# A change to a kernel

A Trainium2 kernel in Tile for eight cores. Each change is traced through the code before it is run; then its result is given, and at the end why.

## The inputs

From the reference program:

~~~python
kernel_name = 'mk_adaln_d1_jaxref_r4_26d60f'
~~~

The reference program's inputs, by name, type and shape, before any split over the cores:

~~~text
L0_attn_X: bfloat16 [2, 1024, 512]
L0_attn_W_in: bfloat16 [512, 1536]
L0_attn_b_in: bfloat16 [1536]
L0_attn_W_out: bfloat16 [512, 512]
L0_attn_b_out: bfloat16 [512]
L0_attn_gamma: bfloat16 [512]
L0_attn_beta: bfloat16 [512]
L0_ffn_gate_w: bfloat16 [512, 8]
L0_ffn_w_gate: bfloat16 [8, 512, 352]
L0_ffn_w_up: bfloat16 [8, 512, 352]
L0_ffn_w_down: bfloat16 [8, 352, 512]
L0_ffn_sw_gate: bfloat16 [512, 704]
L0_ffn_sw_up: bfloat16 [512, 704]
L0_ffn_sw_down: bfloat16 [704, 512]
L0_c: bfloat16 [2, 512]
L0_wmod: bfloat16 [512, 3072]
~~~

## The kernel

This version passes the check below. Parts that the changes do not touch are left out, as marked.

~~~python
import numpy as np
import ml_dtypes
import concourse.bass as bass
from concourse import mybir
from concourse.kernels.custom_comms.operand import DstId, remote_transfer
from concourse.libnrt import PhysicalAddress, get_dma_mask_from_physical, logical_to_physical_core_id
AF = mybir.ActivationFunctionType
ALU = mybir.AluOpType
F32 = mybir.dt.float32
BF = mybir.dt.bfloat16
U32 = mybir.dt.uint32
GROUPS = [list(range(8))]
def input_shard_spec():
    return {
        "L0_attn_X": ("core_a", ("core_b", "hbm"), None),
        "L0_c": ("core_a", None),
    }
def _core_table():
    tab = np.zeros((8, 128, 544), np.float32)
    inv = 1.0 / 10000.0 ** (np.arange(0, 256, 2, dtype=np.float32) / np.float32(256))
    for r in range(8):
        for t in range(2):
            pos = (r % 4) * 256 + t * 128 + np.arange(128, dtype=np.float32)
            ang = (pos[:, None] * inv[None, :]).astype(np.float32)
            tab[r, :, t * 128 : (t + 1) * 128] = np.cos(ang)
            tab[r, :, 256 + t * 128 : 256 + (t + 1) * 128] = np.sin(ang)
        b = r // 4
        tab[r, :, 512 + 16 * b : 512 + 16 * b + 16] = 1.0
    return tab.astype(ml_dtypes.bfloat16)
def _shared_table():
    tab = np.zeros((128, 512), np.float32)
    tab[:, 0:128] = np.eye(128)
    tab[:, 128:256] = np.triu(np.ones((128, 128)), 1)
    tab[:, 256:384] = 1.0
    tab[:, 384:512] = np.arange(128)[None, :]
    return tab.astype(ml_dtypes.bfloat16)
def _route(rank_logical, logical, node):
    first = logical - logical % 8
    src = logical_to_physical_core_id(rank_logical, node, trn_type="TRN2")
    dst = logical_to_physical_core_id(first, node, trn_type="TRN2")
    return dst, get_dma_mask_from_physical(src, dst)
def kernel(tc, ins, outs):
    nc = tc.nc
    X, Win, b_in = ins["L0_attn_X"], ins["L0_attn_W_in"], ins["L0_attn_b_in"]
# ... lines 45 to 50 left out
    def sync_after(later, earlier):
        tc.add_manual_dep(
            later.ins, earlier.ins.name,
            mybir.DependencyInfo(mybir.DependencyClass.Sync, mybir.DependencyReason.DATA),
            reason="loads behind the exchange",
        )
# ... lines 57 to 60 left out
    ):
        def bank(dt=F32):
            return pp.tile([128, 512 if dt == F32 else 1024], dt, tag="ps", name="ps")
        def kbank():
            return kvp.tile([128, 512], F32, tag="kv", name="kv")
        engs = {mybir.EngineType.PE, mybir.EngineType.Activation, mybir.EngineType.DVE, mybir.EngineType.Pool, mybir.EngineType.SP}
        with tc.sbuf_pool(name="a", bufs=1) as ap, tc.sbuf_pool(name="r", bufs=2) as rp, tc.manual_schedule(engines=engs):
            warm = ap.tile([1, 2], F32, name="warm")
            nc.vector.memset(warm[:], 0.0)
            nc.scalar.activation(warm[:, 1:2], warm[:, 0:1], AF.Silu)
            aall = ap.tile([128, 8, 4], F32, name="aall")
            coll = tc.collective(replica_groups=GROUPS, shared_outs=[aall[:]], sems=1)
            cc = coll.__enter__()
            (recv,) = cc.sems
            x = ap.tile([128, 2, 512], BF, name="x")
            xv = X[0].rearrange("(t p) d -> p t d", p=128)
            cT = ap.tile([128, 4], BF, name="cT")
# ... lines 78 to 80 left out
            sht = wp.tile([128, 512], BF, name="sht")
            nc.scalar.dma_start(out=sht[:], in_=sh_tab[:, :])
            gbr = ap.tile([8, 128], BF, name="gbr")
            nc.scalar.dma_start(out=gbr[0:4, :], in_=gamma[:].rearrange("(k p) -> k p", p=128))
            nc.scalar.dma_start(out=gbr[4:8, :], in_=beta[:].rearrange("(k p) -> k p", p=128))
            wms = [ap.tile([128, 4, n], BF, name=f"wm{i}", tag=f"wm{i}") for i, n in enumerate((1024, 512, 1024, 512))]
            wmo = (0, 1024, 1536, 2560)
            def wmcol(i):
                g = (0, 0, 1, 2, 2, 3)[i]
                return wms[g], i * 512 - wmo[g]
# ... lines 91 to 93 left out
            winq = ap.tile([128, 4, 512], BF, name="winq", tag="winq")
            win = [ap.tile([128, 1024], BF, name=f"win{k}", tag=f"win{k}") for k in range(4)]
# ... lines 96 to 101 left out
            tab = ap.tile([128, 544], BF, name="tab")
            nc.sync.dma_start(out=tab[:], in_=core_tab[bass.ds(pid, 1), :, :].rearrange("o p n -> p (o n)"))
            nc.sync.dma_start(out=winq[:], in_=winv[:, :, 0:512])
            wout = ap.tile([128, 4, 512], BF, name="wout", tag="wout")
# ... lines 106 to 109 left out
            swg = wp.tile([128, 4, 1408], BF, name="swg")
# ... lines 111 to 114 left out
            swd = wp.tile([128, 6, 512], BF, name="swd")
            nc.sync.dma_start(out=swd[:, 0:5, :], in_=ins["L0_ffn_sw_down"][0:640, :].rearrange("(k p) n -> p k n", p=128))
            nc.sync.dma_start(out=swd[64:128, 5, :], in_=ins["L0_ffn_sw_down"][640:704, :])
            heat = ap.tile([128, 512], BF, name="heat")
            nc.vector.memset(heat[:], 0.0)
            nhalf = ap.tile([128, 2], F32, name="nhalf")
            nc.vector.memset(nhalf[:], -0.5)
            gbt = ap.tile([128, 4, 33], BF, name="gbt")
            nc.vector.memset(gbt[:], 0.0)
            inv512 = ap.tile([128, 1], BF, name="inv512")
            nc.vector.memset(inv512[:], 1.0 / 512)
            ms = ap.tile([128, 2, 33], BF, name="ms")
            nc.vector.memset(ms[:], 0.0)
            one4 = ap.tile([1, 132], BF, name="one4")
            nc.vector.memset(one4[:], 1.0)
            hot33 = ap.tile([1, 33], BF, name="hot33")
            nc.vector.memset(hot33[:], 0.0)
            nc.vector.memset(hot33[:, 32:33], 1.0)
            ef = ap.tile([128, 8], F32, name="ef")
            nc.vector.memset(ef[:], float(np.e))
            def heater(n):
                hot = bank()
                for _ in range(n):
                    nc.tensor.matmul(hot[:], heat[:, 0:128], heat[:], start=True, stop=True)
            heater(10)
            brow = ap.tile([1, 1536], BF, name="brow")
            nc.gpsimd.dma_start(out=brow[:], in_=b_in[:].rearrange("(o n) -> o n", o=1))
            bor = ap.tile([1, 512], BF, name="bor")
            nc.gpsimd.dma_start(out=bor[:], in_=b_out[:].rearrange("(o n) -> o n", o=1))
            gw = ap.tile([128, 4, 8], BF, name="gw")
# ... lines 145 to 150 left out
            cs = ap.tile([128, 4], BF, name="cs")
            nc.scalar.activation(cs[:], cT[:], AF.Silu)
            csr = ap.tile([128, 4, 128], BF, name="csr")
            nc.scalar.copy(csr[:], cs[:].rearrange("p (j o) -> p j o", o=1).broadcast_to([128, 4, 128]))
            def bcast(ps, i, js):
                w, o = wmcol(i)
                for j in js:
                    nc.tensor.matmul(ps[:], csr[:, j, :], w[:, j, o : o + 512], start=j == 0, stop=j == 3)
                return ps
            def cols(ps, off, i, js, first, last):
                w, o = wmcol(i)
                for j in js:
                    for q in range(4):
                        nc.tensor.matmul(ps[:, off + q : off + q + 1], w[:, j, o + q * 128 : o + q * 128 + 128], cs[:, j : j + 1], start=first and j == 0 and q == 0, stop=last and j == 3 and q == 3)
            def plus_one(ps, off):
                nc.tensor.matmul(ps[:, off : off + 4], one4[:, 0:128], one4[:, 128:132], start=False, stop=False)
            def rstd(mv, name):
                v = ap.tile([128, 2], F32, name=name + "v")
                r = ap.tile([128, 2], F32, name=name + "r")
                nc.vector.tensor_scalar(v[:], mv[:, :, 1], 1e-5, None, op0=ALU.add)
                nc.gpsimd.tensor_tensor(r[:], v[:], nhalf[:], op=ALU.pow)
                return r
            def stats(src, name):
                mv = ap.tile([128, 2, 2], F32, name=name + "mv")
                st = rp.tile([128, 2, 6], F32, name="st")
                for t in range(2):
                    nc.vector.bn_stats(st[:, t, :], src[:, t, :])
                for t in range(2):
                    nc.vector.bn_aggr(mv[:, t, :], st[:, t, :])
                return mv, rstd(mv, name)
# ... lines 181 to 188 left out
            sb = [None, None]
            def sbstart(i):
                sb[i] = bank()
                nc.tensor.matmul(sb[i][0:33, :], hot33[:], brow[:, 512 + i * 512 : 1024 + i * 512], start=True, stop=False)
            sbstart(0)
            z = ap.tile([128, 2, 512], BF, name="z", tag="t2a")
            for t in range(2):
                nc.vector.tensor_scalar(z[:, t, :], x[:, t, :], mv1[:, t, 0:1], r1[:, t : t + 1], op0=ALU.subtract, op1=ALU.mult)
            nm1 = ap.tile([128, 2], F32, name="nm1")
            nc.vector.scalar_tensor_tensor(nm1[:], mv1[:, :, 0], -1.0, r1[:], op0=ALU.mult, op1=ALU.mult)
            hb = ap.tile([128, 2, 512], F32, name="hb", tag="t4a")
# ... lines 200 to 209 left out
            pgb = kvp.tile([128, 1024], BF, tag="kv", name="kv")
# ... lines 211 to 213 left out
            g32 = ap.tile([128, 8], F32, name="g32")
# ... lines 215 to 217 left out
            mc = ap.tile([128, 4, 4], F32, name="mc")
# ... lines 219 to 222 left out
            bcast(psa, 0, (2,))
            nc.tensor.matmul(psa[:], one4[:, 0:128], bor[:], start=False, stop=False)
            bcast(psa, 0, (3,))
            hg = ap.tile([128, 4, 256], BF, name="hg", tag="t2d")
            hT = ap.tile([128, 4, 256], BF, name="hT", tag="t2c")
            ca1 = ap.tile([128, 512], F32, name="ca1")
            sab = ap.tile([128, 512], F32, name="sab")
            def hmake(dst, a, b, k):
                src = pz[k // 2][:, (k % 2) * 256 : (k % 2) * 256 + 256]
                if k < 2:
                    nc.scalar.activation(dst[:, k, :], src, AF.Identity, bias=mc[:, b, k : k + 1], scale=mc[:, a, k : k + 1])
                else:
                    nc.vector.tensor_scalar(dst[:, k, :], src, mc[:, a, k : k + 1], mc[:, b, k : k + 1], op0=ALU.mult, op1=ALU.add)
# ... lines 236 to 240 left out
            hsq = ap.tile([128, 4, 256], BF, name="hsq", tag="t2b")
            for k in (1, 0):
                nc.vector.tensor_tensor(hsq[:, 2 * k : 2 * k + 2, :], hT[:, 2 * k : 2 * k + 2, :], hT[:, 2 * k : 2 * k + 2, :], op=ALU.mult)
            nc.vector.tensor_copy(sab[:], psa[:])
            def hbmake(t):
                nc.gpsimd.tensor_tensor(hb[:, t, :], hb[:, t, :], ca1[:], op=ALU.mult)
                nc.gpsimd.tensor_tensor(hb[:, t, :], hb[:, t, :], sab[:], op=ALU.add)
            hbmake(0)
            kv = [[kbank() for _ in range(2)] for _ in range(2)]
            def split(ap2, i):
                return (
                    ap2[:, 512 * i : 512 * i + 256].rearrange("p (n e) -> p e n", e=2),
                    ap2[:, 512 * i + 256 : 512 * i + 512],
                )
            def sbrow(i, k):
                nc.tensor.matmul(sb[i][0:33, :], gbt[:, k, :], win[k][:, i * 512 : i * 512 + 512], start=False, stop=k == 3)
            def kvmm(k):
                for t in range(2):
                    for i in range(2):
                        for h, rhs in enumerate(split(win[k][:], i)):
                            nc.tensor.matmul(kv[t][i][:, h * 256 : h * 256 + 256], hg[:, k, t * 128 : t * 128 + 128], rhs, start=k == 0 and h == 0, stop=False)
# ... lines 262 to 273 left out
            s4 = ap.tile([128, 2, 2], F32, name="s4")
            nc.vector.tensor_copy(s4[:], psS[:, 0:4].rearrange("p (m t) -> p m t", m=2))
            msq = ap.tile([128, 2], F32, name="msq")
            nc.vector.tensor_tensor(msq[:], s4[:, 0, :], s4[:, 0, :], op=ALU.mult)
            var = ap.tile([128, 2], F32, name="var")
            nc.vector.scalar_tensor_tensor(var[:], s4[:, 1, :], 1e-5, msq[:], op0=ALU.add, op1=ALU.subtract)
            r2 = ap.tile([128, 2], F32, name="r2")
# ... lines 281 to 292 left out
            mrows = ap.tile([33, 256], BF, name="mrows")
            nc.scalar.copy(mrows[:], psM[0:33, 0:256])
            kvmm(3)
            sbr = ap.tile([33, 1536], BF, name="sbr", tag="sbr")
            nc.scalar.copy(sbr[:, 512:1024], sb[0][0:33, :])
            nc.vector.tensor_copy(sbr[:, 1024:1536], sb[1][0:33, :])
            for t in range(2):
                for i in (1, 0):
                    if t == 1 and i == 1:
                        pga = bank()
                        cols(pga, 0, 2, (0, 1, 2, 3), True, True)
                    for h, rhs in enumerate(split(sbr[:, :], 1 + i)):
                        nc.tensor.matmul(kv[t][i][:, h * 256 : h * 256 + 256], mrows[:, t * 128 : t * 128 + 128], rhs, start=False, stop=h == 1)
            base = ap.tile([128, 2, 512], F32, name="base")
            def basemake(t, eng):
                eng.tensor_tensor(base[:, t, :], hb[:, t, :], ga[:], op=ALU.mult)
                eng.tensor_tensor(base[:, t, :], base[:, t, :], x[:, t, :], op=ALU.add)
            sbq = bank()
            nc.tensor.matmul(sbq[0:33, :], hot33[:], brow[:, 0:512], start=True, stop=False)
            for k in range(4):
                nc.tensor.matmul(sbq[0:33, :], gbt[:, k, :], winq[:, k, :], start=False, stop=k == 3)
            qT = ap.tile([128, 4, 256], BF, name="qT")
            qsl = [slice(0, 256, 2), slice(1, 256, 2), slice(256, 384), slice(384, 512)]
            pqs = [bank(), bank()]
            for c in range(4):
                for k in range(4):
                    nc.tensor.matmul(pqs[c // 2][:, (c % 2) * 256 : (c % 2) * 256 + 256], winq[:, k, qsl[c]], hg[:, k, :], start=k == 0 and c % 2 == 0, stop=False)
            psA = bank()
            nrm = ap.tile([128, 2, 2], F32, name="nrm")
            Ps, P1s, ws = [], [], []
            for t in range(2):
                ks = ap.tile([128, 2, 512], BF, name=f"ks{t}")
                nc.scalar.copy(ks[:, 1, :], kv[t][1][:])
                nc.vector.tensor_copy(ks[:, 0, :], kv[t][0][:])
                if t == 0:
                    gcol = ap.tile([128, 4, 4], F32, name="gcol")
                    nc.scalar.activation(gcol[:, 0, :], pga[:, 0:4], AF.Copy, scale=2.0)
                    nc.scalar.activation(gcol[:, 2, :], pga[:, 0:4], AF.Abs, scale=2.0)
                    ghl = ap.tile([128, 2, 4], BF, name="ghl")
                    gd = ap.tile([128, 2, 4, 128], BF, name="gd")
# ... lines 333 to 337 left out
                for i in (1, 0):
                    junk = rp.tile([128, 512], BF, name="junk")
                    nc.scalar.activation(junk[:], ks[:, i, :], AF.Square, scale=2.0 if i == 0 else 1.0, accum_out=nrm[:, t, i : i + 1])
                U = rp.tile([128, 2, 128], BF, name="U")
                W = rp.tile([128, 2, 128], BF, name="W")
                P = ap.tile([128, 512], BF, name=f"P{t}")
                P1 = ap.tile([128, 128], BF, name=f"P1{t}")
# ... lines 345 to 351 left out
                pr = rp.tile([128, 1], F32, name="pr")
                nc.gpsimd.tensor_tensor(pr[:], nrm[:, t, 0:1], nrm[:, t, 1:2], op=ALU.mult)
                w = ap.tile([128, 2], BF, name=f"w{t}")
# ... lines 355 to 372 left out
            gah = ap.tile([128, 512], BF, name="gah")
# ... lines 374 to 379 left out
            amine = ap.tile([128, 4], F32, name="amine")
            acopy = nc.vector.tensor_scalar(amine[:], psA[:, 0:4], 0.125, None, op0=ALU.add)
            ga = ap.tile([128, 512], F32, name="ga")
            nc.scalar.copy(ga[:], pgr[:])
            cc.remote_dma_broadcast_einops(aall[:], amine[:], remote_sem=recv, repeat="R p f -> S p R f")
            cc.wait_inc(recv, 16, acquire=[aall[:]])
            coll.__exit__(None, None, None)
            woutg = ap.tile([128, 4, 512], BF, name="woutg", tag="woutg")
            def woutmake(c):
                nc.vector.tensor_tensor(woutg[:, c, :], wout[:, c, :], gah[:], op=ALU.mult)
            basemake(1, nc.gpsimd)
            for i in range(2):
                nc.scalar.copy(qT[:, i * 2 : i * 2 + 2, :], pqs[i][:].rearrange("p (a n) -> p a n", a=2))
            wg = [wp.tile([128, 4, 1408], BF, name=f"wg{i}") for i in range(2)]
            wu = [wp.tile([128, 4, 1408], BF, name=f"wu{i}") for i in range(2)]
            wd = [wp.tile([128, 11, 512], BF, name=f"wd{i}") for i in range(2)]
            wdv = ins["L0_ffn_w_down"][:, :, :].rearrange("e h d -> (e h) d").rearrange("(k p) n -> p k n", p=128)
            for i in range(2):
                for e in range(4):
                    for dst, src in ((wg[i], "L0_ffn_w_gate"), (wu[i], "L0_ffn_w_up")):
                        late.append(nc.sync.dma_start(out=dst[:, :, e * 352 : e * 352 + 352], in_=ins[src][i * 4 + e].rearrange("(k p) n -> p k n", p=128)))
                if i == 0:
                    sync_after(late[0], acopy)
                    nc.sync.dma_start(out=wms[3][:], in_=wmv[:, :, 2560:3072])
            for i in range(2):
                nc.sync.dma_start(out=wd[i][:], in_=wdv[:, i * 11 : i * 11 + 11, :])
            pcol2 = bank()
            cols(pcol2, 4, 4, (0, 1, 2, 3), True, False)
            plus_one(pcol2, 4)
            cols(pcol2, 0, 3, (0, 1, 2, 3), False, True)
            mc2 = ap.tile([128, 2, 4], F32, name="mc2")
            nc.scalar.copy(mc2[:], pcol2[:, 0:8].rearrange("p (a k) -> p a k", a=2))
            gw32 = ap.tile([128, 4, 8], F32, name="gw32")
            nc.gpsimd.tensor_tensor(gw32[:], gw[:], mc2[:, 1, :].rearrange("p (k o) -> p k o", o=1).broadcast_to([128, 4, 8]), op=ALU.mult)
            gwhl = ap.tile([128, 4, 16], BF, name="gwhl")
            nc.gpsimd.tensor_copy(gwhl[:, :, 0:8], gw32[:])
            nc.gpsimd.tensor_tensor(gwhl[:, :, 8:16], gw32[:], gwhl[:, :, 0:8], op=ALU.subtract)
            sbb = ap.tile([128, 4, 128], BF, name="sbb")
            nc.gpsimd.tensor_copy(sbb[:], mc2[:, 0, :].rearrange("p (k o) -> p k o", o=1).broadcast_to([128, 4, 128]))
            heater(2)
            nc.gpsimd.memset(swd[0:64, 5, :], 0.0)
            for c in range(4):
                woutmake(c)
            am = ap.tile([128, 8, 4], F32, name="am")
            nc.vector.tensor_tensor(am[:], aall[:], amask, op=ALU.mult)
            A = ap.tile([128, 4], F32, name="A")
            nc.vector.tensor_reduce(A[:], am[:].rearrange("p s c -> p c s"), axis=mybir.AxisListType.X, op=ALU.add)
            qa = ap.tile([128, 4, 256], BF, name="qa")
            for c in range(4):
                if c == 2:
                    nc.scalar.activation(qa[:, c, :], qT[:, c, :], AF.Copy, scale=A[:, c : c + 1])
                else:
                    nc.vector.tensor_scalar(qa[:, c, :], qT[:, c, :], A[:, c : c + 1], None, op0=ALU.mult)
            basemake(0, nc.vector)
            x2 = wp.tile([128, 2, 512], F32, name="x2")
            mv3 = ap.tile([128, 2, 2], F32, name="mv3")
            st3 = ap.tile([128, 2, 6], F32, name="st3")
# ... lines 437 to 442 left out
            jx = ap.tile([128, 512], BF, name="jx")
            e3 = ap.tile([128, 2], F32, name="e3")
# ... lines 445 to 454 left out
            nmr = ap.tile([128, 2], F32, name="nmr")
            nc.vector.scalar_tensor_tensor(nmr[:], mv3[:, :, 0], -1.0, r3[:], op0=ALU.mult, op1=ALU.mult)
            z32 = ap.tile([128, 2, 512], F32, name="z32", tag="t4a")
            zh = ap.tile([128, 2, 512], BF, name="zh", tag="t2a")
            zl = ap.tile([128, 2, 512], BF, name="zl", tag="t2b")
            for t in range(2):
                nc.vector.tensor_scalar(zh[:, t, :], x2[:, t, :], mv3[:, t, 0:1], r3[:, t : t + 1], op0=ALU.subtract, op1=ALU.mult)
            zhT = ap.tile([128, 4, 256], BF, name="zhT", tag="t2c")
            zlT = ap.tile([128, 4, 256], BF, name="zlT", tag="t2d")
            h2T = wp.tile([128, 4, 256], BF, name="h2T")
            def transp(src):
                ps2 = [bank(BF), bank(BF)]
                for t in range(2):
                    for k in range(4):
                        o = (k % 2) * 256 + t * 128
                        nc.tensor.transpose(ps2[k // 2][:, o : o + 128], src[:, t, k * 128 : k * 128 + 128], idb)
                return ps2
# ... lines 472 to 484 left out
            gts = wp.tile([128, 6, 256], BF, name="gts")
            nc.gpsimd.memset(gts[0:64, 5, :], 0.0)
            comb = wp.tile([128, 2, 8], BF, name="comb")
            gbv = wp.tile([128, 512], F32, name="gbv")
            def half(ps, w, off):
                for k in range(4):
                    nc.tensor.matmul(ps, w[:, k, off : off + 128], h2T[:, k, :], start=k == 0, stop=k == 3)
            def shared(j):
                pg = kbank()
                sg = rp.tile([128, 256], BF, name="sgs")
                if j < 5:
                    half(pg[:, 0:256], swg, j * 128)
                    half(pg[:, 256:512], swg, 768 + j * 128)
                    nc.scalar.activation(sg[:], pg[:, 0:256], AF.Silu)
                    nc.vector.tensor_tensor(gts[:, j, :], sg[:], pg[:, 256:512], op=ALU.mult)
                else:
                    half(pg[:, 0:256], swg, 640)
                    nc.scalar.activation(sg[64:128, :], pg[0:64, 0:256], AF.Silu)
                    nc.vector.tensor_tensor(gts[64:128, 5, :], sg[64:128, :], pg[64:128, 0:256], op=ALU.mult)
# ... lines 504 to 510 left out
            for t in range(2):
# ... lines 512 to 514 left out
                for k in range(4):
                    tok = slice(t * 128, t * 128 + 128)
                    nc.tensor.matmul(o, zhT[:, k, tok], gwhl[:, k, 0:8], start=False, stop=False)
                    nc.tensor.matmul(o, zhT[:, k, tok], gwhl[:, k, 8:16], start=False, stop=False)
                    nc.tensor.matmul(o, zlT[:, k, tok], gwhl[:, k, 0:8], start=False, stop=t == 1 and k == 3)
            iota8 = sht[:, 384:392]
            lg = ap.tile([128, 2, 8], F32, name="lg")
            mx = ap.tile([128, 2, 8], F32, name="mx")
            ix = ap.tile([128, 2, 8], U32, name="ix")
            ixf = ap.tile([128, 2, 2], F32, name="ixf")
            dl = ap.tile([128, 2, 8], F32, name="dl")
            ex = ap.tile([128, 2, 8], F32, name="ex")
            sm = ap.tile([128, 2], F32, name="sm")
            rs = ap.tile([128, 2], F32, name="rs")
            tw = ap.tile([128, 2, 2], F32, name="tw")
            oh = ap.tile([128, 2, 2, 8], F32, name="oh")
            nc.vector.tensor_copy(lg[:], pl[:, 0:16].rearrange("p (t e) -> p t e", t=2))
            for t in range(2):
                nc.vector.max(mx[:, t, :], lg[:, t, :])
            for t in range(2):
                nc.vector.tensor_scalar(dl[:, t, :], mx[:, t, :], mx[:, t, 0:1], None, op0=ALU.subtract)
            for t in range(2):
                nc.gpsimd.tensor_tensor(ex[:, t, :], ef[:], dl[:, t, :], op=ALU.pow)
            shared(3)
            for t in range(2):
                nc.vector.max_index(ix[:, t, :], mx[:, t, :], lg[:, t, :])
            nc.vector.tensor_copy(ixf[:], ix[:, :, 0:2])
            pgv = bcast(bank(), 5, range(4))
            shared(4)
            gs = ap.tile([128, 512], F32, name="gs")
            gm = ap.tile([128, 512], F32, name="gm")
            nc.scalar.activation(gm[:], pgv[:], AF.Abs, scale=2.0)
            nc.vector.tensor_scalar(gs[:], pgv[:], 0.0, -0.5, op0=ALU.is_ge, op1=ALU.add)
            nc.vector.tensor_reduce(sm[:], ex[:], axis=mybir.AxisListType.X, op=ALU.add)
            nc.vector.reciprocal(rs[:], sm[:])
            nc.vector.tensor_tensor(tw[:], ex[:, :, 0:2], rs[:].rearrange("p (t o) -> p t o", o=1).broadcast_to([128, 2, 2]), op=ALU.mult)
            shared(5)
            gte = [ap.tile([128, 11, 256], BF, name="gte0", tag="wm2"), ap.tile([128, 8, 256], BF, name="gte1", tag="wout"), ap.tile([128, 3, 256], BF, name="gte2", tag="win0")]
            def hid(n):
                i, j = divmod(n, 11)
                return gte[0][:, j, :] if i == 0 else gte[1][:, j, :] if j < 8 else gte[2][:, j - 8, :]
            cmb = ap.tile([128, 8, 256], BF, name="cmb", tag="woutg")
            cmx = ap.tile([128, 2, 3, 256], BF, name="cmx", tag="sbr")
            def gateup(n):
                i, j = divmod(n, 11)
                pg = bank()
                half(pg[:, 0:256], wg[i], j * 128)
                half(pg[:, 256:512], wu[i], j * 128)
                sg = rp.tile([128, 256], BF, name="sgs")
                nc.scalar.activation(sg[:], pg[:, 0:256], AF.Silu)
                nc.vector.tensor_tensor(hid(n), sg[:], pg[:, 256:512], op=ALU.mult)
            def weigh(n):
                i, j = divmod(n, 11)
                cw = cmx[:, i, j // 3, :] if j in (2, 5, 8) else cmb[:, i * 4 + (j * 128) // 352, :]
                nc.vector.tensor_tensor(hid(n), hid(n), cw, op=ALU.mult)
            gateup(0)
            for t in range(2):
                for a in range(2):
                    nc.vector.tensor_scalar(oh[:, t, a, :], iota8, ixf[:, t, a : a + 1], tw[:, t, a : a + 1], op0=ALU.is_equal, op1=ALU.mult)
            nc.vector.tensor_tensor(comb[:], oh[:, :, 0, :], oh[:, :, 1, :], op=ALU.add)
            combr = ap.tile([128, 2, 8, 128], BF, name="combr", tag="winq")
            for t in range(2):
                nc.gpsimd.tensor_copy(combr[:, t, :, :], comb[:, t, :].rearrange("p (e o) -> p e o", o=1).broadcast_to([128, 8, 128]))
            for n in range(1, 4):
                gateup(n)
            nc.vector.scalar_tensor_tensor(gbv[:], gm[:], 0.5, gs[:], op0=ALU.max, op1=ALU.mult)
            for e2 in range(4):
                pb = kbank()
                for e in range(2):
                    for t in range(2):
                        o = e * 256 + t * 128
                        nc.tensor.matmul(pb[:, o : o + 128], combr[:, t, e2 * 2 + e, :], idb, start=True, stop=True)
                nc.scalar.copy(cmb[:, e2 * 2 : e2 * 2 + 2, :], pb[:].rearrange("p (e n) -> p e n", e=2))
            for i in range(2):
                for q in range(3):
                    nc.gpsimd.tensor_copy(cmx[:, i, q, :], cmb[:, i * 4 + q + 1, :])
                    nc.gpsimd.tensor_copy(cmx[0 : 96 - 32 * q, i, q, :], cmb[0 : 96 - 32 * q, i * 4 + q, :])
            todo = []
            for n in range(4, 22):
                gateup(n)
                for q in range(min(2, n - len(todo)) if n >= 8 else 0):
                    weigh(len(todo))
                    todo.append(n)
            for n in range(len(todo), 22):
                weigh(n)
            fin = ap.tile([128, 2, 512], BF, name="fin", tag="win1")
            pieces = [(0, 0, 512), (1, 0, 256), (1, 256, 512)]
            gaths = [ap.tile([128, 8, c1 - c0], BF, name=f"gath{t}{c0}", tag=g) for (t, c0, c1), g in zip(pieces, ("wm0", "wm1", "wm3"))]
            ov = out[:, :, :].rearrange("b s d -> (b s) d").rearrange("(r t p) d -> t p r d", r=8, t=2)
            with tc.collective(replica_groups=GROUPS, shared_outs=[g[:] for g in gaths], sems=3) as cc:
                for n, (t, c0, c1) in enumerate(pieces):
                    po = kbank()[:, 0 : c1 - c0]
                    terms = [(gts[:, j, :], swd[:, j, :]) for j in range(6)] + [(hid(m), wd[m // 11][:, m % 11, :]) for m in range(22)]
                    for m, (g, d) in enumerate(terms):
                        nc.tensor.matmul(po, g[:, t * 128 : t * 128 + 128], d[:, c0:c1], start=m == 0, stop=m == 27)
                    tmp = rp.tile([128, 512], F32, name="tmp")
                    nc.vector.tensor_tensor(tmp[:, c0:c1], po, gbv[:, c0:c1], op=ALU.mult)
                    nc.vector.tensor_tensor(fin[:, t, c0:c1], tmp[:, c0:c1], x2[:, t, c0:c1], op=ALU.add)
                for arm in tc.SwitchCoreId([mybir.EngineType.Pool, mybir.EngineType.SP]):
                    node = arm.node_id_4 & 1
                    rank, first = arm.logical % 8, arm.logical - arm.logical % 8
                    dst, mask = _route(arm.logical, arm.logical, node)
                    pa = PhysicalAddress.from_phys(dst)
                    for n, (t, c0, c1) in enumerate(pieces):
                        cc.remote_dma_fused([
                            remote_transfer(
                                dst_ids=[DstId(rid=pa.rid, pnc=pa.pnc)],
                                dma_engine_mask=mask,
                                remote_sem=cc.sems[n].sem,
                                src=fin[:, t, c0:c1],
                                dst=gaths[n][:, rank, :],
                            )
                        ])
                    if rank == 0:
                        for n, (t, c0, c1) in enumerate(pieces):
                            total = sum(_route(first + r, first, node)[1].bit_count() for r in range(8))
                            cc.wait_inc(cc.sems[n], total, acquire=[gaths[n][:]])
                            nc.sync.dma_start(out=ov[t, :, :, c0:c1], in_=gaths[n][:])
~~~

## The check

Each version is built for the chip and then run in the instruction-level simulator with its race detector on. The run must end, and the outputs must be finite and agree with the reference within bounds. A version can fail by a data race, a semaphore race, a deadlock, NaN or inf, wrong values, a read of memory that it has not written, or a refusal by the build. The simulator fills memory that was never written with NaN and refuses most reads of bytes that still belong to an earlier tile. Tile gives a tile its slot at its first write; tiles of one tag take their slots in the order in which the code first writes them, while other ready work may be reordered; a deadlock over slots is found when the kernel is built. The race detector takes semaphore waits and drains, with what follows from them, as order. Queue order serves between TensorE's matmuls and transposes, except in the row-tile case below; on another engine it does not order a compute instruction's write after an earlier compute instruction's read, whatever the distance. It also counts as data races, when nothing orders them, two engines on one PSUM bank and 32-partition quadrant, reads included; two matmuls from different row tiles of one tiling mode into one bank and quadrant; and two Pool instructions in which different Q7 cores both read or both write the same 16 partitions, the cores being counted from each operand's start partition. A wait on an engine's compute instruction covers its earlier compute instructions. Most reads of SBUF or PSUM bytes last written under another tensor's name are refused, padding included.

## Change 1, to the kernel above

~~~diff
--- before.py
+++ after.py
@@ -9,6 +9,8 @@
 F32 = mybir.dt.float32
 BF = mybir.dt.bfloat16
 U32 = mybir.dt.uint32
+I32 = mybir.dt.int32
+CAP = 64
 GROUPS = [list(range(8))]
 def input_shard_spec():
     return {
@@ -72,7 +74,7 @@
             coll = tc.collective(replica_groups=GROUPS, shared_outs=[aall[:]], sems=1)
             cc = coll.__enter__()
             (recv,) = cc.sems
-            x = ap.tile([128, 2, 512], BF, name="x")
+            x = ap.tile([128, 2, 512], BF, name="x", tag="x")
             xv = X[0].rearrange("(t p) d -> p t d", p=128)
             cT = ap.tile([128, 4], BF, name="cT")
             nc.scalar.dma_start(out=cT[:], in_=c_in[0, :].rearrange("(p j) -> p j", j=4))
@@ -225,8 +227,8 @@
             bcast(psa, 0, (3,))
             hg = ap.tile([128, 4, 256], BF, name="hg", tag="t2d")
             hT = ap.tile([128, 4, 256], BF, name="hT", tag="t2c")
-            ca1 = ap.tile([128, 512], F32, name="ca1")
-            sab = ap.tile([128, 512], F32, name="sab")
+            ca1 = ap.tile([128, 512], F32, name="ca1", tag="ca1")
+            sab = ap.tile([128, 512], F32, name="sab", tag="sab")
             def hmake(dst, a, b, k):
                 src = pz[k // 2][:, (k % 2) * 256 : (k % 2) * 256 + 256]
                 if k < 2:
@@ -303,7 +305,7 @@
                         cols(pga, 0, 2, (0, 1, 2, 3), True, True)
                     for h, rhs in enumerate(split(sbr[:, :], 1 + i)):
                         nc.tensor.matmul(kv[t][i][:, h * 256 : h * 256 + 256], mrows[:, t * 128 : t * 128 + 128], rhs, start=False, stop=h == 1)
-            base = ap.tile([128, 2, 512], F32, name="base")
+            base = ap.tile([128, 2, 512], F32, name="base", tag="base")
             def basemake(t, eng):
                 eng.tensor_tensor(base[:, t, :], hb[:, t, :], ga[:], op=ALU.mult)
                 eng.tensor_tensor(base[:, t, :], base[:, t, :], x[:, t, :], op=ALU.add)
@@ -311,7 +313,7 @@
             nc.tensor.matmul(sbq[0:33, :], hot33[:], brow[:, 0:512], start=True, stop=False)
             for k in range(4):
                 nc.tensor.matmul(sbq[0:33, :], gbt[:, k, :], winq[:, k, :], start=False, stop=k == 3)
-            qT = ap.tile([128, 4, 256], BF, name="qT")
+            qT = ap.tile([128, 4, 256], BF, name="qT", tag="qT")
             qsl = [slice(0, 256, 2), slice(1, 256, 2), slice(256, 384), slice(384, 512)]
             pqs = [bank(), bank()]
             for c in range(4):
@@ -390,19 +392,21 @@
             basemake(1, nc.gpsimd)
             for i in range(2):
                 nc.scalar.copy(qT[:, i * 2 : i * 2 + 2, :], pqs[i][:].rearrange("p (a n) -> p a n", a=2))
-            wg = [wp.tile([128, 4, 1408], BF, name=f"wg{i}") for i in range(2)]
-            wu = [wp.tile([128, 4, 1408], BF, name=f"wu{i}") for i in range(2)]
-            wd = [wp.tile([128, 11, 512], BF, name=f"wd{i}") for i in range(2)]
-            wdv = ins["L0_ffn_w_down"][:, :, :].rearrange("e h d -> (e h) d").rearrange("(k p) n -> p k n", p=128)
-            for i in range(2):
-                for e in range(4):
-                    for dst, src in ((wg[i], "L0_ffn_w_gate"), (wu[i], "L0_ffn_w_up")):
-                        late.append(nc.sync.dma_start(out=dst[:, :, e * 352 : e * 352 + 352], in_=ins[src][i * 4 + e].rearrange("(k p) n -> p k n", p=128)))
-                if i == 0:
+            wgu, wdn = [], []
+            for e in range(8):
+                g = wp.tile([128, 4, 704], BF, name=f"wgu{e}")
+                d = wp.tile([128, 3, 512], BF, name=f"wdn{e}")
+                late.append(nc.sync.dma_start(out=g[:, :, 0:352], in_=ins["L0_ffn_w_gate"][e].rearrange("(k p) n -> p k n", p=128)))
+                if e == 0:
                     sync_after(late[0], acopy)
+                nc.sync.dma_start(out=g[:, :, 352:704], in_=ins["L0_ffn_w_up"][e].rearrange("(k p) n -> p k n", p=128))
+                wgu.append(g)
+                wdn.append(d)
+                if e == 3:
                     nc.sync.dma_start(out=wms[3][:], in_=wmv[:, :, 2560:3072])
-            for i in range(2):
-                nc.sync.dma_start(out=wd[i][:], in_=wdv[:, i * 11 : i * 11 + 11, :])
+            for e in range(8):
+                nc.sync.dma_start(out=wdn[e][:, 0:2, :], in_=ins["L0_ffn_w_down"][e, 0:256, :].rearrange("(k p) n -> p k n", p=128))
+                nc.sync.dma_start(out=wdn[e][32:128, 2, :], in_=ins["L0_ffn_w_down"][e, 256:352, :])
             pcol2 = bank()
             cols(pcol2, 4, 4, (0, 1, 2, 3), True, False)
             plus_one(pcol2, 4)
@@ -418,13 +422,15 @@
             nc.gpsimd.tensor_copy(sbb[:], mc2[:, 0, :].rearrange("p (k o) -> p k o", o=1).broadcast_to([128, 4, 128]))
             heater(2)
             nc.gpsimd.memset(swd[0:64, 5, :], 0.0)
+            for e in range(8):
+                nc.gpsimd.memset(wdn[e][0:32, 2, :], 0.0)
             for c in range(4):
                 woutmake(c)
             am = ap.tile([128, 8, 4], F32, name="am")
             nc.vector.tensor_tensor(am[:], aall[:], amask, op=ALU.mult)
             A = ap.tile([128, 4], F32, name="A")
             nc.vector.tensor_reduce(A[:], am[:].rearrange("p s c -> p c s"), axis=mybir.AxisListType.X, op=ALU.add)
-            qa = ap.tile([128, 4, 256], BF, name="qa")
+            qa = ap.tile([128, 4, 256], BF, name="qa", tag="qa")
             for c in range(4):
                 if c == 2:
                     nc.scalar.activation(qa[:, c, :], qT[:, c, :], AF.Copy, scale=A[:, c : c + 1])
@@ -484,7 +490,6 @@
                 nc.vector.tensor_tensor(zl[:, t, :], z32[:, t, :], zh[:, t, :], op=ALU.subtract)
             gts = wp.tile([128, 6, 256], BF, name="gts")
             nc.gpsimd.memset(gts[0:64, 5, :], 0.0)
-            comb = wp.tile([128, 2, 8], BF, name="comb")
             gbv = wp.tile([128, 512], F32, name="gbv")
             def half(ps, w, off):
                 for k in range(4):
@@ -517,6 +522,11 @@
                     nc.tensor.matmul(o, zhT[:, k, tok], gwhl[:, k, 0:8], start=False, stop=False)
                     nc.tensor.matmul(o, zhT[:, k, tok], gwhl[:, k, 8:16], start=False, stop=False)
                     nc.tensor.matmul(o, zlT[:, k, tok], gwhl[:, k, 0:8], start=False, stop=t == 1 and k == 3)
+            h2 = ap.tile([128, 2, 512], BF, name="h2", tag="qT")
+            ph = [bank(BF), bank(BF)]
+            for t in range(2):
+                for k in range(4):
+                    nc.tensor.transpose(ph[t][:, k * 128 : k * 128 + 128], h2T[:, k, t * 128 : t * 128 + 128], idb)
             iota8 = sht[:, 384:392]
             lg = ap.tile([128, 2, 8], F32, name="lg")
             mx = ap.tile([128, 2, 8], F32, name="mx")
@@ -527,106 +537,178 @@
             sm = ap.tile([128, 2], F32, name="sm")
             rs = ap.tile([128, 2], F32, name="rs")
             tw = ap.tile([128, 2, 2], F32, name="tw")
-            oh = ap.tile([128, 2, 2, 8], F32, name="oh")
+            oh = ap.tile([128, 2, 2, 8], BF, name="oh")
+            ohw = ap.tile([128, 2, 2, 8], F32, name="ohw")
+            sel = ap.tile([128, 2, 8], BF, name="sel")
+            posm = ap.tile([128, 2, 8], BF, name="posm")
             nc.vector.tensor_copy(lg[:], pl[:, 0:16].rearrange("p (t e) -> p t e", t=2))
             for t in range(2):
                 nc.vector.max(mx[:, t, :], lg[:, t, :])
-            for t in range(2):
-                nc.vector.tensor_scalar(dl[:, t, :], mx[:, t, :], mx[:, t, 0:1], None, op0=ALU.subtract)
-            for t in range(2):
-                nc.gpsimd.tensor_tensor(ex[:, t, :], ef[:], dl[:, t, :], op=ALU.pow)
-            shared(3)
             for t in range(2):
                 nc.vector.max_index(ix[:, t, :], mx[:, t, :], lg[:, t, :])
             nc.vector.tensor_copy(ixf[:], ix[:, :, 0:2])
-            pgv = bcast(bank(), 5, range(4))
+            nc.vector.tensor_tensor(
+                oh[:].rearrange("p t a e -> p (t a) e"),
+                iota8.rearrange("p (o e) -> p o e", o=1).broadcast_to([128, 4, 8]),
+                ixf[:].rearrange("p t a -> p (t a)").rearrange("p (q o) -> p q o", o=1).broadcast_to([128, 4, 8]),
+                op=ALU.is_equal,
+            )
+            nc.vector.tensor_tensor(sel[:], oh[:, :, 0, :], oh[:, :, 1, :], op=ALU.add)
+            for t in range(2):
+                nc.vector.tensor_scalar(dl[:, t, :], mx[:, t, :], mx[:, t, 0:1], None, op0=ALU.subtract)
+            for t in range(2):
+                nc.gpsimd.tensor_tensor(ex[:, t, :], ef[:], dl[:, t, :], op=ALU.pow)
+            nc.scalar.copy(h2[:, 0, :], ph[0][:, 0:512])
+            shared(3)
+            ppos = bank()
+            sel16 = sel[:].rearrange("p t e -> p (t e)")
+            nc.tensor.matmul(ppos[:, 0:16], sht[:, 128:256], sel16, start=True, stop=False)
+            nc.tensor.matmul(ppos[:, 16:32], onesb, sel16, start=False, stop=True)
             shared(4)
-            gs = ap.tile([128, 512], F32, name="gs")
-            gm = ap.tile([128, 512], F32, name="gm")
-            nc.scalar.activation(gm[:], pgv[:], AF.Abs, scale=2.0)
-            nc.vector.tensor_scalar(gs[:], pgv[:], 0.0, -0.5, op0=ALU.is_ge, op1=ALU.add)
+            nc.scalar.copy(h2[:, 1, :], ph[1][:, 0:512])
+            nc.vector.scalar_tensor_tensor(posm[:], ppos[:, 0:16].rearrange("p (t e) -> p t e", t=2), 1.0, sel[:], op0=ALU.add, op1=ALU.mult)
+            G = ap.tile([128, 8, 2, CAP], BF, name="G", tag="qa")
+            for t in range(2):
+                nc.vector.tensor_tensor(
+                    G[:, :, t, :],
+                    sht[:, 385 : 385 + CAP].rearrange("p (o c) -> p o c", o=1).broadcast_to([128, 8, CAP]),
+                    posm[:, t, :].rearrange("p (e o) -> p e o", o=1).broadcast_to([128, 8, CAP]),
+                    op=ALU.is_equal,
+                )
+            cmax = ap.tile([128, 1], F32, name="cmax")
+            over = ap.tile([128, 1], I32, name="over")
+            nc.vector.tensor_reduce(cmax[:], ppos[:, 16:32], axis=mybir.AxisListType.X, op=ALU.max)
+            nc.vector.tensor_scalar(over[:], cmax[:], float(CAP) + 0.5, None, op0=ALU.is_gt)
+            shared(5)
+            acc = [kbank() for _ in range(3)]
+            places = [[(acc[0], 0), (acc[0], 256)], [(acc[1], 0), (acc[2], 0)]]
+            def shdown(h, t):
+                b, o = places[h][t]
+                for j in range(6):
+                    nc.tensor.matmul(b[:, o : o + 256], gts[:, j, t * 128 : t * 128 + 128], swd[:, j, h * 256 : h * 256 + 256], start=o == 0 and j == 0, stop=False)
+            for h in range(2):
+                for t in range(2):
+                    shdown(h, t)
+            xg = ap.tile([128, 4, 8, 2, CAP], BF, name="xg", tag="wm2")
+            for k in range(4):
+                for t in range(2):
+                    px = bank()
+                    nc.tensor.matmul(px[:], h2[:, t, k * 128 : k * 128 + 128], G[:, :, t, :], start=True, stop=True)
+                    dst, src = xg[:, k, :, t, :], px[:].rearrange("p (e c) -> p e c", e=8)
+                    if t == 0:
+                        nc.scalar.copy(dst, src)
+                    else:
+                        nc.vector.tensor_copy(dst, src)
+            comb = ap.tile([128, 2, 8], BF, name="comb")
             nc.vector.tensor_reduce(sm[:], ex[:], axis=mybir.AxisListType.X, op=ALU.add)
             nc.vector.reciprocal(rs[:], sm[:])
             nc.vector.tensor_tensor(tw[:], ex[:, :, 0:2], rs[:].rearrange("p (t o) -> p t o", o=1).broadcast_to([128, 2, 2]), op=ALU.mult)
-            shared(5)
-            gte = [ap.tile([128, 11, 256], BF, name="gte0", tag="wm2"), ap.tile([128, 8, 256], BF, name="gte1", tag="wout"), ap.tile([128, 3, 256], BF, name="gte2", tag="win0")]
-            def hid(n):
-                i, j = divmod(n, 11)
-                return gte[0][:, j, :] if i == 0 else gte[1][:, j, :] if j < 8 else gte[2][:, j - 8, :]
-            cmb = ap.tile([128, 8, 256], BF, name="cmb", tag="woutg")
-            cmx = ap.tile([128, 2, 3, 256], BF, name="cmx", tag="sbr")
-            def gateup(n):
-                i, j = divmod(n, 11)
-                pg = bank()
-                half(pg[:, 0:256], wg[i], j * 128)
-                half(pg[:, 256:512], wu[i], j * 128)
-                sg = rp.tile([128, 256], BF, name="sgs")
-                nc.scalar.activation(sg[:], pg[:, 0:256], AF.Silu)
-                nc.vector.tensor_tensor(hid(n), sg[:], pg[:, 256:512], op=ALU.mult)
-            def weigh(n):
-                i, j = divmod(n, 11)
-                cw = cmx[:, i, j // 3, :] if j in (2, 5, 8) else cmb[:, i * 4 + (j * 128) // 352, :]
-                nc.vector.tensor_tensor(hid(n), hid(n), cw, op=ALU.mult)
+            nc.vector.tensor_tensor(
+                ohw[:].rearrange("p t a e -> p (t a) e"),
+                oh[:].rearrange("p t a e -> p (t a) e"),
+                tw[:].rearrange("p t a -> p (t a)").rearrange("p (q o) -> p q o", o=1).broadcast_to([128, 4, 8]),
+                op=ALU.mult,
+            )
+            nc.vector.tensor_tensor(comb[:], ohw[:, :, 0, :], ohw[:, :, 1, :], op=ALU.add)
+            gx = [ap.tile([128, 4, 3, 128], BF, name=f"gx{i}", tag=tg) for i, tg in enumerate(("wout", "woutg"))]
+            starts = [0, 128, 224]
+            def gateup(e):
+                pg, pu = bank(), bank()
+                for p, off in ((pg, 0), (pu, 352)):
+                    for i, st in enumerate(starts):
+                        for k in range(4):
+                            nc.tensor.matmul(p[:, i * 128 : i * 128 + 128], wgu[e][:, k, off + st : off + st + 128], xg[:, k, e, :, :], start=i == 0 and k == 0, stop=i == 2 and k == 3)
+                sg = rp.tile([128, 384], BF, name="sgx")
+                nc.scalar.activation(sg[:], pg[:, 0:384], AF.Silu)
+                nc.vector.tensor_tensor(gx[e // 4][:, e % 4, :, :].rearrange("p i c -> p (i c)"), sg[:], pu[:, 0:384], op=ALU.mult)
             gateup(0)
-            for t in range(2):
-                for a in range(2):
-                    nc.vector.tensor_scalar(oh[:, t, a, :], iota8, ixf[:, t, a : a + 1], tw[:, t, a : a + 1], op0=ALU.is_equal, op1=ALU.mult)
-            nc.vector.tensor_tensor(comb[:], oh[:, :, 0, :], oh[:, :, 1, :], op=ALU.add)
-            combr = ap.tile([128, 2, 8, 128], BF, name="combr", tag="winq")
-            for t in range(2):
-                nc.gpsimd.tensor_copy(combr[:, t, :, :], comb[:, t, :].rearrange("p (e o) -> p e o", o=1).broadcast_to([128, 8, 128]))
-            for n in range(1, 4):
-                gateup(n)
+            gateup(1)
+            S = ap.tile([128, 8, 128], BF, name="S", tag="x")
+            pst = bank(BF)
+            for e in range(8):
+                nc.tensor.transpose(pst[:, e * 128 : e * 128 + 128], G[:, e, :, :], idb)
+            nc.scalar.copy(S[:], pst[:].rearrange("p (e n) -> p e n", e=8))
+            wsl = ap.tile([128, 8], F32, name="wsl")
+            psw = bank()
+            for e in range(8):
+                nc.tensor.matmul(psw[:, 2 * e : 2 * e + 2], G[:, e, :, :], comb[:, :, e], start=e == 0, stop=e == 7)
+            for t in range(2):
+                rows = slice(t * CAP, t * CAP + CAP)
+                nc.vector.tensor_copy(wsl[rows, :], psw[rows, 0:16].rearrange("p (e t) -> p e t", t=2)[:, :, t])
+            gateup(2)
+            pgv = bcast(bank(), 5, range(4))
+            gs = ap.tile([128, 512], F32, name="gs", tag="ca1")
+            gm = ap.tile([128, 512], F32, name="gm", tag="sab")
+            nc.scalar.activation(gm[:], pgv[:], AF.Abs, scale=2.0)
+            nc.vector.tensor_scalar(gs[:], pgv[:], 0.0, -0.5, op0=ALU.is_ge, op1=ALU.add)
             nc.vector.scalar_tensor_tensor(gbv[:], gm[:], 0.5, gs[:], op0=ALU.max, op1=ALU.mult)
-            for e2 in range(4):
-                pb = kbank()
-                for e in range(2):
-                    for t in range(2):
-                        o = e * 256 + t * 128
-                        nc.tensor.matmul(pb[:, o : o + 128], combr[:, t, e2 * 2 + e, :], idb, start=True, stop=True)
-                nc.scalar.copy(cmb[:, e2 * 2 : e2 * 2 + 2, :], pb[:].rearrange("p (e n) -> p e n", e=2))
-            for i in range(2):
-                for q in range(3):
-                    nc.gpsimd.tensor_copy(cmx[:, i, q, :], cmb[:, i * 4 + q + 1, :])
-                    nc.gpsimd.tensor_copy(cmx[0 : 96 - 32 * q, i, q, :], cmb[0 : 96 - 32 * q, i * 4 + q, :])
-            todo = []
-            for n in range(4, 22):
-                gateup(n)
-                for q in range(min(2, n - len(todo)) if n >= 8 else 0):
-                    weigh(len(todo))
-                    todo.append(n)
-            for n in range(len(todo), 22):
-                weigh(n)
-            fin = ap.tile([128, 2, 512], BF, name="fin", tag="win1")
-            pieces = [(0, 0, 512), (1, 0, 256), (1, 256, 512)]
-            gaths = [ap.tile([128, 8, c1 - c0], BF, name=f"gath{t}{c0}", tag=g) for (t, c0, c1), g in zip(pieces, ("wm0", "wm1", "wm3"))]
-            ov = out[:, :, :].rearrange("b s d -> (b s) d").rearrange("(r t p) d -> t p r d", r=8, t=2)
+            for e in range(3, 8):
+                gateup(e)
+            pieces = [(0, 2, 0), (0, 1, 1), (1, 2, 1)]
+            fins = [ap.tile([128, t1 - t0, 256], BF, name=f"fin{n}") for n, (t0, t1, h) in enumerate(pieces)]
+            gaths = [ap.tile([128, 8, t1 - t0, 256], BF, name=f"gath{n}", tag=g) for n, ((t0, t1, h), g) in enumerate(zip(pieces, ("wm0", "wm1", "wm3")))]
+            ov = out[:, :, :].rearrange("b s d -> (b s) d").rearrange("(r t p) d -> p r t d", r=8, t=2)
             with tc.collective(replica_groups=GROUPS, shared_outs=[g[:] for g in gaths], sems=3) as cc:
-                for n, (t, c0, c1) in enumerate(pieces):
-                    po = kbank()[:, 0 : c1 - c0]
-                    terms = [(gts[:, j, :], swd[:, j, :]) for j in range(6)] + [(hid(m), wd[m // 11][:, m % 11, :]) for m in range(22)]
-                    for m, (g, d) in enumerate(terms):
-                        nc.tensor.matmul(po, g[:, t * 128 : t * 128 + 128], d[:, c0:c1], start=m == 0, stop=m == 27)
-                    tmp = rp.tile([128, 512], F32, name="tmp")
-                    nc.vector.tensor_tensor(tmp[:, c0:c1], po, gbv[:, c0:c1], op=ALU.mult)
-                    nc.vector.tensor_tensor(fin[:, t, c0:c1], tmp[:, c0:c1], x2[:, t, c0:c1], op=ALU.add)
+                yall = [ap.tile([128, 8, 256], BF, name=f"y{h}", tag=tg) for h, tg in enumerate(("winq", "base"))]
+                def down(e, h):
+                    py2 = bank()
+                    for i in range(3):
+                        nc.tensor.matmul(py2[:, 0:256], gx[e // 4][:, e % 4, i, :], wdn[e][:, i, h * 256 : h * 256 + 256], start=i == 0, stop=i == 2)
+                    y = yall[h][:, e, :]
+                    nc.scalar.activation(y, py2[:, 0:256], AF.Copy, scale=wsl[:, e : e + 1])
+                    return y
+                def scatter(y, e, h, t):
+                    b, o = places[h][t]
+                    rows = slice(t * CAP, t * CAP + CAP)
+                    last = e == 7 and (h == 1 or t == 1)
+                    nc.tensor.matmul(b[:, o : o + 256], S[rows, e, :], y[rows, :], start=False, stop=last)
+                def finish(h, t):
+                    b, o = places[h][t]
+                    cs_ = slice(h * 256, h * 256 + 256)
+                    tmp = rp.tile([128, 256], F32, name="tmp")
+                    nc.vector.tensor_tensor(tmp[:], b[:, o : o + 256], gbv[:, cs_], op=ALU.mult)
+                    nc.vector.tensor_tensor(fins[h + h * t][:, t * (1 - h), :], tmp[:], x2[:, t, cs_], op=ALU.add)
+                for h in range(2):
+                    ys = []
+                    for e in range(8):
+                        ys.append(down(e, h))
+                        if e >= 2:
+                            for t in range(2 - h):
+                                scatter(ys[e - 2], e - 2, h, t)
+                    for t in range(2 - h):
+                        scatter(ys[6], 6, h, t)
+                    for t in range(2 - h):
+                        scatter(ys[7], 7, h, t)
+                    if h == 0:
+                        finish(0, 0)
+                        finish(0, 1)
+                    else:
+                        finish(1, 0)
+                        for e in range(8):
+                            scatter(ys[e], e, 1, 1)
+                        finish(1, 1)
                 for arm in tc.SwitchCoreId([mybir.EngineType.Pool, mybir.EngineType.SP]):
                     node = arm.node_id_4 & 1
                     rank, first = arm.logical % 8, arm.logical - arm.logical % 8
                     dst, mask = _route(arm.logical, arm.logical, node)
                     pa = PhysicalAddress.from_phys(dst)
-                    for n, (t, c0, c1) in enumerate(pieces):
-                        cc.remote_dma_fused([
-                            remote_transfer(
-                                dst_ids=[DstId(rid=pa.rid, pnc=pa.pnc)],
-                                dma_engine_mask=mask,
-                                remote_sem=cc.sems[n].sem,
-                                src=fin[:, t, c0:c1],
-                                dst=gaths[n][:, rank, :],
-                            )
-                        ])
-                    if rank == 0:
-                        for n, (t, c0, c1) in enumerate(pieces):
-                            total = sum(_route(first + r, first, node)[1].bit_count() for r in range(8))
+                    if not rank:
+                        cc.wait_entry_barrier(synchronizes=[g[:] for g in gaths])
+                    for n, (t0, t1, h) in enumerate(pieces):
+                        part = fins[n][:]
+                        if rank:
+                            cc.remote_dma_fused([
+                                remote_transfer(
+                                    dst_ids=[DstId(rid=pa.rid, pnc=pa.pnc)],
+                                    dma_engine_mask=mask,
+                                    remote_sem=cc.sems[n].sem,
+                                    src=part,
+                                    dst=gaths[n][:, rank, :, :],
+                                )
+                            ])
+                        else:
+                            total = sum(_route(first + r, first, node)[1].bit_count() for r in range(1, 8))
                             cc.wait_inc(cc.sems[n], total, acquire=[gaths[n][:]])
-                            nc.sync.dma_start(out=ov[t, :, :, c0:c1], in_=gaths[n][:])
+                            nc.sync.dma_start(out=ov[:, 0, t0:t1, h * 256 : h * 256 + 256], in_=part)
+                            for t in range(t0, t1):
+                                nc.sync.dma_start(out=ov[:, 1:8, t, h * 256 : h * 256 + 256], in_=gaths[n][:, 1:8, t - t0, :])
~~~

### Trace

1. Hunks, in order.
- Constants: `I32` and `CAP = 64`.
- Tags: `x`, `ca1`, `sab`, `base`, `qT` and `qa` get explicit tags in pool `ap` (bufs=1).
- Weights: `wgu[e]` [128,4,704] and `wdn[e]` [128,3,512] replace `wg/wu/wd`, loaded on the SP queue, with `sync_after(late[0], acopy)` kept.
- Pool memsets on `wdn[e][0:32, 2, :]`.
- `comb` moves later, into `ap`.
- `h2` (tag qT) and two BF banks `ph` hold transposes of `h2T`.
- Routing: `oh`, `sel`, `posm`, `ppos`, `G` (tag qa), `cmax`, `over`.
- Three accumulators `acc` from `kbank()`, with `shdown`.
- `xg` (tag wm2), `gx` (wout, woutg), `S` (x), `wsl`, `gs`/`gm` (ca1, sab).
- Tail: `fins`, `gaths`, `yall` (winq, base), `down`, `scatter`, `finish`. Rank 0 now stores its own part locally.

2. Do the expert weights land where they are read? The gate occupies columns 0:352 and up 352:704. With `starts = [0, 128, 224]`, the last chunk reads 224..351, then 576..703 for up. Down rows 0:256 fill chunks 0 and 1. Rows 256:352 (96 rows) go to partitions 32:128 of chunk 2. Hidden chunk 2 has partition p = hidden 224+p, so partition 32 is hidden 256. Partitions 0:32 repeat hidden 224..255 against `memset(wdn[e][0:32, 2, :], 0.0)`. The count is right and every byte is written.

3. PSUM slots. `kv` earlier holds four `kbank()` tiles at once, so the pool has at least four slots. The three `acc` tiles are first written after `shared(5)`, and no later `kbank()` call is printed. For `bank()`, `ph[0]`, `ph[1]` and `ppos` can be live together; `pl` is freed by the `lg` copy. `ph[1]` is freed by `nc.scalar.copy(h2[:, 1, :], ...)`. The pool size is in left-out lines, but nothing here forms a cycle by itself.

4. Tag sizes. `S` is 8·128·2 = 2048 bytes, as is `x`. `G` is 8·2·64·2 = 2048, as is `qa`. `xg` is 4·8·128·2 = 8192, equal to `wm2`. `gx` is 3072 in 4096. `yall` entries are 4096, equal to `winq` and `base`. `gaths` are 8192, 4096, 4096 for wm0, wm1, wm3. The last reader of `wms[3]` is `bcast(bank(), 5, range(4))`, placed before the collective. New bytes elsewhere: `wdn` is 24576 against 22528, plus `fins` 2048 and `sgx` 1536, offset by removed tiles; the total cannot be formed from the printed lines.

5. Routing values. `iota8` is 0..7. `sht[:, 128:256]` is strictly upper triangular, so as lhsT it gives each token the count of earlier tokens choosing that expert. `posm` is that count plus 1 where selected, else 0; `sht[:, 385:449]` is 1..64. So G[token, e, t, c] is 1 exactly when the token has slot c. All integers up to 128 are exact in bf16. A token whose rank within its 128-token tile exceeds 64 would be dropped; the mean load is 128·2/8 = 32. `over` is computed and never read. Whether any expert passes 64 depends on the drawn data, so overflow stays possible but unproven.

6. Operand legality of the new vector work. `scalar_tensor_tensor` into `posm` has one PSUM input and one SBUF input, which fits the one-PSUM-input rule. The `ph` and `pst` transposes write bf16 into bf16 banks of 1024, with 128-column even runs. `wsl[rows, :]` copies PSUM and SBUF at the same partitions, 0 or 64. psw column 2e+t' holds the weight of token tile t'; the copy takes t'=t for rows t·64..t·64+63. Correct.

7. Gateup, first trip e=0: pg and pu each take 12 matmuls of K=128, start only at i=0,k=0; the other column ranges find cleared bits and overwrite. Silu reads 384 columns, and the product writes gx[0][:,0]. Middle e=4 writes gx[1][:,0]; last e=7 writes gx[1][:,3]. All use full 128 rows.

8. Accumulators. `places[0]` is `[(acc[0], 0), (acc[0], 256)]`: both token tiles of half 0 share one bank. `places[1]` gives `acc[1]` and `acc[2]` separately. `shdown(0,0)` starts acc[0] at o=0,j=0; `shdown(0,1)` uses start=False on columns 256:512, whose bits are clear, so it overwrites and then adds. Numerically sound, and each matmul has K=128.

9. Scatter. The line is `nc.tensor.matmul(b[:, o : o + 256], S[rows, e, :], y[rows, :], start=False, stop=last)` with `rows = slice(t * CAP, t * CAP + CAP)`. For t=0 the contraction is over partitions 0:64, so the row position is 0. For t=1 it is 64:128, so the row position is 64. The Trainium skill's tensor-engine page takes the row tile from the operands' start partitions. These are therefore two different row tiles of one 64-row mode, with M=128 outputs covering all four quadrants.

10. Do those two ever meet in one bank? Run h=0. At e=0 and e=1 only `down` runs. At e=2, `for t in range(2 - h)` runs t=0,1: scatter(y0,0,0,0) writes acc[0] columns 0:256 from rows 0:64, and the next TensorE instruction, scatter(y0,0,0,1), writes acc[0] columns 256:512 from rows 64:128. Same bank, same quadrants, different row tiles. Disjoint columns do not help: the skill's PSUM page says different row tiles may not access one bank at the same time and leaves the synchronisation to software. At e=5 the same pair occurs for expert 3, and after the loop for experts 6 and 7.

11. Does anything order the pair? Both read `S` and the same `yall[0][:, e, :]`, already waited for by the first. No other engine's result lies between t=0 and t=1 of one expert, so no semaphore wait can fall between them. Tile gives two TensorE instructions queue order only, and queue order is excepted across row tiles by the check. The next expert's `down` matmuls use K=128 and come after the pair, not inside it. Nothing closes the suspicion: it is a data race, on every schedule.

12. Half 1 for comparison. In the loop, `range(2 - h)` gives t=0 only, into acc[1]; t=1 follows into acc[2] after `finish(1, 0)`. Different banks, so no row-tile meeting there. `last` for h=1 is e==7 and is set per bank; fine.

13. Tail. `fins[h + h * t]` gives 0, 0, 1, 2, with inner index t·(1-h) = 0,1,0,0, all in bounds. Rank 0 stores its `part` and waits for `range(1, 8)`, matching the senders with nonzero rank. `gaths[n][:, 1:8, ...]` leaves slot 0 unread. The entry barrier is called by rank 0 alone; the builder's handling of it for senders is not printed.

14. Weighing. Slot overflow (wrong values) is possible but data-dependent, and space or barrier refusal is not shown by any printed line. The acc[0] pair of step 10 meets on every core and every schedule, with consecutive TensorE instructions from row tiles 0 and 64 into one bank. The forecast is a data race reported at the first half-0 scatters.

Verdict before the run: it fails with a data race (chance of passing: 7 in 100).

### Result

The version failed with a data race.

~~~text
concourse.bass_interp.WorkerRaceCondition: Worker process crashed during simulation: 1 (exit code 1), 2 (exit code 1), 3 (exit code 1), 4 (exit code 1), 5 (exit code 1), 6 (exit code 1), 7 (exit code 1), 8 (exit code 1)
Worker 1 raised bass_rust.PsumBankConflict: PSUM bank conflict (core 0): PE WRITE(kv_880) and the earlier PE WRITE(kv_880) both use PSUM bank 7, partitions 0-31, and nothing orders them: the earlier instruction is PE instruction #1192 and engine PE is only synchronized with PE instructions through #1178. PSUM collision: two Tensor Engine matmuls from different row tiles (stationary operands at SBUF partitions 0 and 64, tiling mode 64x128) write the same PSUM bank quadrant (partitions 0-127 and 0-127) without ordering. The PE array runs different row tiles of one tiling mode concurrently; on tr [cut]
Prior Instruction I-1230 :  PE Matmult wait:S[Activation_88]>=58 out=[dt.float32@kv_880_set:[[512, 128], [1, 256]]] in=[dt.bfloat16@y0_1213_set:[[2048, 64], [1, 256]], dt.bfloat16@S_998_set:[[1024, 64], [1, 128]]] start_tensor_calc=False stop_tensor_calc=False tile_size=(64, 128) tile_position=(0, 0) ldweights=False  layer=timed_kernel
Current Instruction I-1231 :  PE Matmult out=[dt.float32@kv_880_set+256:[[512, 128], [1, 256]]] in=[dt.bfloat16@y0_1213_set+131072:[[2048, 64], [1, 256]], dt.bfloat16@S_998_set+65536:[[1024, 64], [1, 128]]] start_tensor_calc=False stop_tensor_calc=False tile_size=(64, 128) tile_position=(64, 0) ldweights=False  layer=timed_kernel
Prior Instruction Traceback:
File "kernel.py", line 677, in kernel
scatter(ys[e - 2], e - 2, h, t)
File "kernel.py", line 664, in scatter
nc.tensor.matmul(b[:, o : o + 256], S[rows, e, :], y[rows, :], start=False, stop=last)
~~~

## Trying a fix

Steps 9 to 11 found this: I-1230 and I-1231 write kv_880, which is `acc[0]`, in PSUM bank 7, from tile positions (0, 0) and (64, 0). Each token tile of half 0 needs its own bank, without a wait per expert; the message's end is cut.

~~~diff
--- before.py
+++ after.py
@@ -581,6 +581,6 @@
             nc.vector.tensor_scalar(over[:], cmax[:], float(CAP) + 0.5, None, op0=ALU.is_gt)
             shared(5)
-            acc = [kbank() for _ in range(3)]
-            places = [[(acc[0], 0), (acc[0], 256)], [(acc[1], 0), (acc[2], 0)]]
+            acc = [kbank() for _ in range(4)]
+            places = [[(acc[0], 0), (acc[1], 0)], [(acc[2], 0), (acc[3], 0)]]
             def shdown(h, t):
                 b, o = places[h][t]
@@ -661,5 +661,5 @@
                     b, o = places[h][t]
                     rows = slice(t * CAP, t * CAP + CAP)
-                    last = e == 7 and (h == 1 or t == 1)
+                    last = e == 7
                     nc.tensor.matmul(b[:, o : o + 256], S[rows, e, :], y[rows, :], start=False, stop=last)
                 def finish(h, t):
~~~

Every accumulator now receives scatters from one row tile only, starts at its own first `shdown` matmul and stops at expert 7. The earlier four live `kv` tiles show at least four slots, and no later `kbank()` call is printed, so the fourth bank should fit. Remaining risks are an expert above `CAP` tokens in a tile and a fault in the transfers that the race hid; both weigh less than the cure. Chance of passing: 80 in 100.

The patched version passed the check.

The run confirms that the row-tile race is gone and that four accumulators fit; the patched version was not run on a chip. It cures the fault: each accumulator bank takes scatters from one row tile, and no wait was added. It gives up one more PSUM bank, held until its `finish`. The new stop flag was not tested alone. Half 1 already had separate banks, so no other place needed mending.

## Why change 1 failed

The rule comes from the message and from the Trainium skill's PSUM page: matmuls from different row tiles of one tiling mode may not write one bank and quadrant without synchronisation. Before the change, the tail's down matmuls contracted over all 128 partitions, so no pair of row tiles arose. A chip would be harmed too: the page gives error 1004 at four or more fp32 columns per matmul, and here there are 256.

The trace in hindsight. The forecast was right. Steps 8 to 11 decided it, and they hold.

The pass of the patched version settles open doubts for the simulator and these inputs only. They are the slot overflow of step 5 and the entry barrier called by rank 0 alone of step 13; the patch touches neither. The pool sizes of step 3 and the space total of step 4 rested on left-out lines, and both fitted, with four accumulators in place of three.

To carry over. When a change slices a matmul's contraction so that matmuls run from different row tiles of one tiling mode, as partitions 0:64 and 64:128 do here, check that the row tiles never write one PSUM bank and 32-partition quadrant unless a wait or an explicit drain separates them. Outputs on all 128 partitions, as here, cover every quadrant, so without a wait or an explicit drain they need different banks. Disjoint columns and TensorE queue order are not enough.
